# First version of a two-layer graph network (masked attention, then batch-normalised graph convolution) as a five-engine kernel with hand-placed semaphores and weights staged in pieces

A Trainium2 kernel in raw Bass, reviewed for correctness before it was run.

## The reference

~~~python
import numpy as np
import jax
import jax.numpy as jnp
def _softmax(x, axis=-1):
    return jax.nn.softmax(x, axis=axis)
def _gelu(x):
    return jax.nn.gelu(x, approximate=True)
def _silu(x):
    return jax.nn.silu(x)
def _sigmoid(x):
    return jax.nn.sigmoid(x)
def _layernorm(x, axis=-1, eps=1e-05):
    m = jnp.mean(x, axis=axis, keepdims=True)
    v = jnp.var(x, axis=axis, keepdims=True)
    return (x - m) / jnp.sqrt(v + eps)
def _scatter_add(tgt, idx, src, axis=0):
    return tgt.at[idx].add(src)
def _segment_sum(src, seg, n):
    return jax.ops.segment_sum(src, seg, n)
kernel_name = 'mk_gnn_preln_d2_gnn_r8_71c7cb'
def setup_inputs(seed: int=0):
    np.random.seed(seed)
    _w = jnp.asarray
    def _rec_inputs():
        import jax
        import jax.numpy as jnp
        _gk = jax.random.key(seed)
        x = -0.0002928 + 1 * jax.random.normal(jax.random.fold_in(_gk, 1), (1024, 512), jnp.float32)
        src = jax.random.randint(jax.random.fold_in(_gk, 2), (16384,), 0, 1024, jnp.int32)
        dst = jnp.minimum((1024 * jax.random.uniform(jax.random.fold_in(_gk, 3), (16384,)) ** 2.0).astype(jnp.int32), 8191)
        _o = jnp.argsort(dst, stable=True)
        src = src[_o]
        dst = dst[_o]
        return (x, src, dst)
    x, src, dst = _rec_inputs()
    def _L0_gnn_setup():
        import jax, jax.numpy as jnp
        import numpy as np
        NEG = -1000000.0
        key = jax.random.key(seed)
        ks = jax.random.split(key, 8)
        N, D_IN, D_Q, D_K, E = (1024, 512, 512, 512, 32768)
        s = 1.0 / np.sqrt(D_IN)
        return {'x': jax.random.normal(ks[0], (N, D_IN), dtype=jnp.float32), 'edge_index': jax.random.randint(ks[1], (2, E), 0, N, dtype=jnp.int64), 'Wq': jax.random.normal(ks[2], (D_IN, D_Q), dtype=jnp.float32) * s, 'bq': jax.random.normal(ks[3], (D_Q,), dtype=jnp.float32) * 0.01, 'Wk': jax.random.normal(ks[4], (D_IN, D_K), dtype=jnp.float32) * s, 'bk': jax.random.normal(ks[5], (D_K,), dtype=jnp.float32) * 0.01, 'Wv': jax.random.normal(ks[6], (D_IN, D_K), dtype=jnp.float32) * s, 'bv': jax.random.normal(ks[7], (D_K,), dtype=jnp.float32) * 0.01}
    _L0_gnn_all = _L0_gnn_setup()
    _L0_gnn_in = {k: v for k, v in _L0_gnn_all.items() if k in ('Wq', 'bq', 'Wk', 'bk', 'Wv', 'bv')}
    del _L0_gnn_all
    def _L1_gnn_setup():
        import jax, jax.numpy as jnp
        import numpy as np
        N = 1250
        E = 20000
        IN_C = 512
        HID = 512
        OUT_C = 512
        BN_EPS = 1e-05
        key = jax.random.key(seed)
        ks = jax.random.split(key, 8)
        x = jax.random.normal(ks[0], (N, IN_C), dtype=jnp.float32)
        src = jax.random.randint(ks[1], (E,), 0, N)
        off = jax.random.randint(ks[2], (E,), 1, N)
        dst = (src + off) % N
        edge_index = jnp.stack([src, dst]).astype(jnp.int64)
        W1 = jax.random.normal(ks[3], (IN_C, HID), dtype=jnp.float32) * (1.0 / np.sqrt(IN_C))
        b1 = jnp.zeros((HID,), dtype=jnp.float32)
        gamma = jnp.ones((HID,), dtype=jnp.float32)
        beta = jnp.zeros((HID,), dtype=jnp.float32)
        W2 = jax.random.normal(ks[4], (HID, OUT_C), dtype=jnp.float32) * (1.0 / np.sqrt(HID))
        b2 = jnp.zeros((OUT_C,), dtype=jnp.float32)
        return {'x': x, 'W1': W1, 'b1': b1, 'gamma': gamma, 'beta': beta, 'W2': W2, 'b2': b2, 'edge_index': edge_index}
    _L1_gnn_all = _L1_gnn_setup()
    _L1_gnn_in = {k: v for k, v in _L1_gnn_all.items() if k in ('W1', 'b1', 'gamma', 'beta', 'W2', 'b2')}
    del _L1_gnn_all
    return {'x': x, 'src': src, 'dst': dst, 'L0_gnn_Wq': _L0_gnn_in['Wq'], 'L0_gnn_bq': _L0_gnn_in['bq'], 'L0_gnn_Wk': _L0_gnn_in['Wk'], 'L0_gnn_bk': _L0_gnn_in['bk'], 'L0_gnn_Wv': _L0_gnn_in['Wv'], 'L0_gnn_bv': _L0_gnn_in['bv'], 'L1_gnn_W1': _L1_gnn_in['W1'], 'L1_gnn_b1': _L1_gnn_in['b1'], 'L1_gnn_gamma': _L1_gnn_in['gamma'], 'L1_gnn_beta': _L1_gnn_in['beta'], 'L1_gnn_W2': _L1_gnn_in['W2'], 'L1_gnn_b2': _L1_gnn_in['b2']}
def reference(x, src, dst, L0_gnn_Wq, L0_gnn_bq, L0_gnn_Wk, L0_gnn_bk, L0_gnn_Wv, L0_gnn_bv, L1_gnn_W1, L1_gnn_b1, L1_gnn_gamma, L1_gnn_beta, L1_gnn_W2, L1_gnn_b2):
    import jax
    import jax.numpy as jnp
    def _L0_gnn_ref(x, edge_index, Wq, bq, Wk, bk, Wv, bv):
        import jax, jax.numpy as jnp
        import numpy as np
        NEG = -1000000.0
        q = x @ Wq + bq
        k = x @ Wk + bk
        v = x @ Wv + bv
        N = x.shape[0]
        adj = jnp.zeros((N, N), dtype=x.dtype).at[edge_index[0], edge_index[1]].set(1.0)
        a = q @ k.T / jnp.sqrt(jnp.asarray(q.shape[-1], dtype=x.dtype))
        a = a * adj + (1.0 - adj) * NEG
        attn = jax.nn.softmax(a, axis=-1)
        return attn @ v
    def _L1_gnn_ref(x, W1, b1, gamma, beta, W2, b2, edge_index):
        import jax, jax.numpy as jnp
        import numpy as np
        N = 1250
        E = 20000
        IN_C = 512
        HID = 512
        OUT_C = 512
        BN_EPS = 1e-05
        n = x.shape[0]
        loops = jnp.arange(n, dtype=edge_index.dtype)
        src = jnp.concatenate([edge_index[0], loops])
        dst = jnp.concatenate([edge_index[1], loops])
        deg = jax.ops.segment_sum(jnp.ones_like(dst, dtype=x.dtype), dst, num_segments=n)
        dinv = jnp.where(deg > 0, deg ** (-0.5), 0.0)
        w = dinv[src] * dinv[dst]
        def agg(h):
            return jax.ops.segment_sum(w[:, None] * h[dst], src, num_segments=n)
        h = x @ W1 + b1
        h = agg(h)
        mu = jnp.mean(h, axis=0)
        var = jnp.var(h, axis=0)
        h = gamma * (h - mu) * jax.lax.rsqrt(var + BN_EPS) + beta
        h = jax.nn.relu(h)
        h = h @ W2 + b2
        h = agg(h)
        return h
    edge_index = jnp.stack([src, dst])
    h = jnp.maximum(_layernorm(x, axis=-1), 0.0)
    x = x + _L0_gnn_ref(h, edge_index, L0_gnn_Wq, L0_gnn_bq, L0_gnn_Wk, L0_gnn_bk, L0_gnn_Wv, L0_gnn_bv)
    h = jnp.maximum(_layernorm(x, axis=-1), 0.0)
    x = x + _L1_gnn_ref(h, L1_gnn_W1, L1_gnn_b1, L1_gnn_gamma, L1_gnn_beta, L1_gnn_W2, L1_gnn_b2, edge_index)
    return x
_drawn_inputs = setup_inputs
def setup_inputs(seed=0):
    import zlib
    import numpy as np
    out = dict(_drawn_inputs(seed))
    spreads = {'L1_gnn_b1': (0.0, 0.1),
     'L1_gnn_gamma': (1.0, 0.2),
     'L1_gnn_beta': (0.0, 0.1),
     'L1_gnn_b2': (0.0, 0.1)}
    factors = {'L0_gnn_bq': 64.0, 'L0_gnn_bk': 64.0, 'L0_gnn_bv': 6.618}
    for name, (base, spread) in spreads.items():
        noise = np.random.default_rng([zlib.crc32(name.encode()), seed]).standard_normal(out[name].shape)
        drawn = base * np.exp(spread * noise) if base else spread * noise
        out[name] = jnp.asarray(drawn.astype(out[name].dtype))
    for name, factor in factors.items():
        out[name] = (out[name] * factor).astype(out[name].dtype)
    return out
~~~

## The kernel

A first version; none has passed the check yet.

The kernel runs both pre-norm layers on chip. It builds the edge-count matrix from one-hot matmuls, uses it as the attention mask and as the graph-convolution operand, and splits fp32 operands into high and low float32r parts for accurate matmuls. Weights pass through a small shared `stage` buffer, two of the four row blocks at a time; ScalarE writes the high part and GpSimd the low part. The sync engine interleaves these weight loads with the x tiles so that splitting overlaps the count and layernorm phase. Large SBUF regions are reused between phases to fit everything.

~~~python
from contextlib import ExitStack
import concourse.bass as bass
from concourse import mybir
P = 128
N = 1024
D = 512
E = 16384
NT = N // P
KC = D // P
NCH = E // P
HALF = 512
RING = 8
STAGE_K = 2
EXACT = 4096.0
SCALE = float(D) ** -0.5
NEG = -1.0e6
EPS = 1e-5
ALU = mybir.AluOpType
ACT = mybir.ActivationFunctionType
AX = mybir.AxisListType
F32 = mybir.dt.float32
F32R = mybir.dt.float32r
BF16 = mybir.dt.bfloat16
F16 = mybir.dt.float16
I32 = mybir.dt.int32
I16 = mybir.dt.int16
U8 = mybir.dt.uint8
def gnn_kernel(nc, x, src, dst, Wq, bq, Wk, bk, Wv, bv, W1, b1, gamma, beta, W2, b2, out):
    ctx = ExitStack()
    def sb(name, shape, dt, where=ctx):
        return where.enter_context(nc.sbuf_tensor(name, shape, dt))
    def shared(*groups):
        made = []
        for g in groups:
            s = ExitStack()
            made += [sb(name, shape, dt, s) for name, shape, dt in g]
            s.close()
        return made
    def hold(name, kib):
        sb(name, [P, 256 * kib], F32)
    hT, pT, w2, g32 = shared(
        [("hT", [P, 2, KC, N], F32R)],
        [("pT", [P, 2, 2, NT, P], F32R), ("w2", [P, 2, KC, D], F32R)],
        [("g32", [P, KC, N], F32)])
    hold("region_hT", 32)
    wA, x1 = shared([("wA", [P, 2, KC, D], F32R)], [("x1", [P, NT, D], F32)])
    hold("region_wA", 16)
    wB = sb("wB", [P, 2, KC, D], F32R)
    qh, src_oh, dst_oh, adjT, iota, edge_i, edge_f, ecol = shared(
        [("qh", [P, NT, 2, KC * P], F32R)],
        [("src_oh", [P, RING, N], BF16), ("dst_oh", [P, RING, P], BF16), ("adjT", [P, 2, N], BF16),
         ("iota", [P, N], F16), ("edge_i", [P, 2, P], I32), ("edge_f", [P, 2, P], F32),
         ("ecol", [P, 2, NCH], F32)])
    hold("region_qh", 32)
    kT, cnt = shared([("kT", [P, 2, KC, N], F32R)], [("cnt", [P, NT, N], F32R)])
    hold("region_kT", 32)
    v, zT = shared([("v", [P, NT, 2, D], F32R)], [("zT", [P, 2, KC, N], F32R)])
    hold("region_v", 32)
    T = sb("T", [P, 2, N], F32)
    stage = sb("stage", [P, STAGE_K, D], F32)
    cnt16 = sb("cnt16", [P, NT, N], I16)
    adj = sb("adj", [P, NT, N], U8)
    xt = sb("xt", [P, 2, D], F32)
    ht = sb("ht", [P, D], F32)
    hnT, res = shared([("hnT", [P, 2, KC * P], F32R)], [("res", [P, N], F32R)])
    hold("region_hnT", 4)
    vb = sb("vb", [P, 2, D], F32)
    bias_row = sb("bias_row", [P, 2, D], F32)
    ident = sb("ident", [P, P], F32)
    identb = sb("identb", [P, P], BF16)
    zerob = sb("zerob", [P, P], BF16)
    ones = sb("ones", [P, P], F32)
    half_pow = sb("half_pow", [P, NT], F32)
    bcol = sb("bcol", [P, 4, KC], F32)
    lohi = sb("lohi", [1, 2 * NT], I32)
    blk0 = sb("blk0", [P, NT], F32)
    chunk1 = sb("chunk1", [P, 2], F32)
    ext = sb("ext", [P, 2], F32)
    hit = sb("hit", [P, 3, NT], F32)
    span = sb("span", [P, 2, NT], F32)
    spanr = sb("spanr", [P, 2, NT], F32)
    lim = sb("lim", [P, 2, NT], F32)
    lsum = sb("lsum", [P, 4, NT], F32)
    lnc = sb("lnc", [P, 6, NT], F32)
    deg = sb("deg", [P, NT], F32)
    dinv = sb("dinv", [P, NT], F32)
    degm = sb("degm", [P, 4], F32)
    flag = sb("flag", [1, 1], I32)
    smx = sb("smx", [P, 4, NT], F32)
    bnst = sb("bnst", [P, 2, 6], F32)
    bnag = sb("bnag", [P, NT, 2], F32)
    bnc = sb("bnc", [P, 4, KC], F32)
    lnb = sb("lnb", [P, 4, NT], F32)
    ps = ctx.enter_context(nc.psum_tensor("ps", [P, 8, HALF], F32))
    bank = lambda b: ps[:, b, :]
    sem_names = """consts edges_in x_in0 x_in1 w_in stage_hi stage_lo bcol_in bias_in b1_in
    edge_f_ready ecol_ps ecol_ready span_ready span_max bounds_ready onehots onehots_used c_done c16
    adjT_ready adj_ps adj_evac  dinv_ready ln_sum ln_mean ln_sq ln_coef h_ready hT_ps hT_hi hT_lo
    q_ps kq_hi kq_lo v_ps v_tmp v_hi v_lo s_ps mask_set masked top_ready exp_done rinv_ready pT_ps p_hi p_lo
    pv_ps x1_ready bn_ready ln2_coef h2_ready h2T_ps h2T_hi h2T_lo w1_ps h1_tmp h1_hi h1_lo
    diag_ready bc_ps bc_ready cnt_ready agg1_ps g_ready gstat z_coef z_ready z_hi z_lo w2_ps h2b_tmp h2b_hi h2b_lo
    agg2_ps out_ready out_done small pool_small flag_max flag_ready res_ready res_used vb_small""".split()
    S = {n: ctx.enter_context(nc.semaphore(n)) for n in sem_names}
    weights = [(Wk, wA), (Wv, wB), (Wq, wA), (W1, wB), (W2, w2)]
    LOADS = KC // STAGE_K
    block = ctx.enter_context(nc.Block())
    @block.sync
    def _(sp):
        sp.dma_start(edge_i[:, 0, :], dst.rearrange("(c j) -> c j", j=P)).then_inc(S["edges_in"], 16)
        sp.dma_start(edge_i[:, 1, :], src.rearrange("(c j) -> c j", j=P)).then_inc(S["edges_in"], 16)
        def load_x(n):
            if 2 <= n < NT + 2:
                sp.wait_ge(S["h_ready"], n - 1)
            if n >= NT + 2:
                sp.wait_ge(S["x1_ready"], n - NT - 1)
            sp.dma_start(xt[:, n % 2, :], x[(n % NT) * P:(n % NT + 1) * P, :]).then_inc(S[f"x_in{n % 2}"], 16)
        def load_w(i):
            w, _ = weights[i]
            for j in range(LOADS):
                n = i * LOADS + j
                if n:
                    sp.wait_ge(S["stage_hi"], n)
                    sp.wait_ge(S["stage_lo"], n)
                sp.dma_start(stage[:, :, :], w.rearrange("(k p) n -> p k n", p=P)[
                    :, j * STAGE_K:(j + 1) * STAGE_K, :]).then_inc(S["w_in"], 16)
        load_x(0)
        load_x(1)
        for i, b in enumerate((bq, bk, gamma, beta)):
            sp.dma_start(bcol[:, i, :], b.rearrange("(c p) -> p c", p=P),
                         allow_slow_non_contiguous=True).then_inc(S["bcol_in"], 16)
        sp.dma_start(bias_row[:, 0, :], bv.rearrange("(o n) -> o n", o=1).to_broadcast([P, D])).then_inc(S["bias_in"], 16)
        sp.dma_start(bias_row[:, 1, :], b1.rearrange("(o n) -> o n", o=1).to_broadcast([P, D])).then_inc(S["b1_in"], 16)
        for t in range(2, NT):
            load_x(t)
            if t == 2:
                load_w(0)
            if t == 5:
                load_w(1)
        load_w(2)
        for t in range(2):
            load_x(NT + t)
        load_w(3)
        load_w(4)
        sp.wait_ge(S["v_tmp"], NT)
        sp.dma_start(bias_row[:, 0, :], b2.rearrange("(o n) -> o n", o=1).to_broadcast([P, D])).then_inc(S["bias_in"], 16)
        for t in range(2, NT):
            load_x(NT + t)
        for t in range(NT):
            sp.wait_ge(S["out_ready"], t + 1)
            sp.dma_start(out[t * P:(t + 1) * P, :], xt[:, t % 2, :]).then_inc(S["out_done"], 16)
        sp.wait_ge(S["out_done"], 16 * NT)
    @block.gpsimd
    def _(pool):
        def pw(out_, in_, w):
            return pool.tensor_tensor(out_, in_, half_pow[:, 0:w], ALU.pow)
        pool.memset(ident[:, :], 0.0).then_inc(S["small"], 1)
        pool.iota(blk0[:, :], pattern=[[P, NT]], base=0, channel_multiplier=0,
                  allow_small_or_imprecise_dtypes=True)
        pool.iota(chunk1[:, 0:1], pattern=[[0, 1]], base=1, channel_multiplier=1,
                  allow_small_or_imprecise_dtypes=True)
        pool.iota(chunk1[:, 1:2], pattern=[[0, 1]], base=NCH, channel_multiplier=-1,
                  allow_small_or_imprecise_dtypes=True)
        pool.wait_ge(S["small"], 1)
        pool.affine_select(out=ident[:, :], in_=ident[:, :], compare_op=ALU.not_equal, fill=1.0, base=0,
                           pattern=[[-1, P]], channel_multiplier=1).then_inc(S["consts"], 1)
        pool.iota(iota[:, :], pattern=[[1, N]], base=0, channel_multiplier=0,
                  allow_small_or_imprecise_dtypes=True).then_inc(S["consts"], 1)
        pool.wait_ge(S["consts"], 1)
        pool.tensor_copy(identb[:, :], ident[:, :])
        pool.memset(half_pow[:, :], -0.5)
        pool.memset(ones[:, :], 1.0)
        pool.memset(zerob[:, :], 0.0).then_inc(S["consts"], 1)
        pool.wait_ge(S["span_ready"], 1)
        pool.partition_all_reduce(spanr[:, :, :].rearrange("p a b -> p (a b)"),
                                  span[:, :, :].rearrange("p a b -> p (a b)"), P,
                                  bass.bass_isa.ReduceOp.max).then_inc(S["span_max"], 1)
        n_small = [0]
        def step(ins):
            n_small[0] += 1
            ins.then_inc(S["pool_small"], 1)
            pool.wait_ge(S["pool_small"], n_small[0])
        def ln1_mean(t):
            pool.wait_ge(S["ln_sum"], t + 1)
            pool.tensor_scalar(lnc[:, 0, t:t + 1], lsum[:, 0, t:t + 1], -1.0 / D, 0.0, ALU.mult,
                               ALU.add).then_inc(S["ln_mean"], 1)
        def ln1_coef(t):
            pool.wait_ge(S["ln_sq"], t + 1)
            step(pool.tensor_scalar(lnc[:, 1, t:t + 1], lsum[:, 1, t:t + 1], 1.0 / D, EPS, ALU.mult, ALU.add))
            step(pw(lnc[:, 2, t:t + 1], lnc[:, 1, t:t + 1], 1))
            pool.tensor_tensor(lnc[:, 3, t:t + 1], lnc[:, 0, t:t + 1], lnc[:, 2, t:t + 1],
                               ALU.mult).then_inc(S["ln_coef"], 1)
        def split_w(i):
            _, w = weights[i]
            for j in range(LOADS):
                n = i * LOADS + j
                ks = slice(j * STAGE_K, (j + 1) * STAGE_K)
                pool.wait_ge(S["stage_hi"], n + 1)
                pool.tensor_tensor(w[:, 1, ks, :], stage[:, :, :], w[:, 0, ks, :].bitcast(F32),
                                   ALU.subtract).then_inc(S["stage_lo"], 1)
        for t in range(NT):
            ln1_mean(t)
            ln1_coef(t)
            if t == 3:
                split_w(0)
            if t == 6:
                split_w(1)
        pool.wait_ge(S["flag_max"], 1)
        pw(dinv[:, :], deg[:, :], NT).then_inc(S["dinv_ready"], 1)
        pool.partition_all_reduce(degm[:, 2:3], degm[:, 1:2], P,
                                  bass.bass_isa.ReduceOp.max).then_inc(S["flag_max"], 1)
        for t in range(NT):
            if t == 1:
                split_w(2)
            pool.wait_ge(S["v_hi"], t + 1)
            pool.tensor_tensor(v[:, t, 1, :], vb[:, t % 2, :], v[:, t, 0, :].bitcast(F32),
                               ALU.subtract).then_inc(S["v_lo"], 1)
        split_w(3)
        def mask_fill(t):
            if t >= 2:
                pool.wait_ge(S["pT_ps"], t - 1)
            pool.memset(T[:, t % 2, :], NEG / SCALE).then_inc(S["mask_set"], 1)
        def ln2_coef(t):
            pool.wait_ge(S["bn_ready"], t + 1)
            step(pool.tensor_scalar(lnb[:, 0, t:t + 1], bnag[:, t, 1:2], 1.0, EPS, ALU.mult, ALU.add))
            step(pw(lnb[:, 1, t:t + 1], lnb[:, 0, t:t + 1], 1))
            step(pool.tensor_scalar(lnb[:, 2, t:t + 1], bnag[:, t, 0:1], -1.0, 0.0, ALU.mult, ALU.add))
            pool.tensor_tensor(lnb[:, 3, t:t + 1], lnb[:, 2, t:t + 1], lnb[:, 1, t:t + 1],
                               ALU.mult).then_inc(S["ln2_coef"], 1)
        mask_fill(0)
        mask_fill(1)
        split_w(4)
        for t in range(NT):
            ln2_coef(t)
            if t + 2 < NT:
                mask_fill(t + 2)
        for c in range(KC):
            pool.wait_ge(S["gstat"], c + 1)
            step(pool.tensor_scalar(bnc[:, 0, c:c + 1], bnag[:, c, 1:2], 1.0, EPS, ALU.mult, ALU.add))
            step(pw(bnc[:, 1, c:c + 1], bnc[:, 0, c:c + 1], 1))
            if c == 0:
                pool.wait_ge(S["bcol_in"], 64)
            step(pool.tensor_tensor(bnc[:, 2, c:c + 1], bnc[:, 1, c:c + 1], bcol[:, 2, c:c + 1], ALU.mult))
            step(pool.tensor_tensor(bnc[:, 0, c:c + 1], bnag[:, c, 0:1], bnc[:, 2, c:c + 1], ALU.mult))
            pool.tensor_tensor(bnc[:, 3, c:c + 1], bcol[:, 3, c:c + 1], bnc[:, 0, c:c + 1],
                               ALU.subtract).then_inc(S["z_coef"], 1)
    @block.scalar
    def _(act):
        def split_w(i):
            _, w = weights[i]
            for j in range(LOADS):
                n = i * LOADS + j
                act.wait_ge(S["w_in"], 16 * (n + 1))
                act.activation(w[:, 0, j * STAGE_K:(j + 1) * STAGE_K, :], stage[:, :, :],
                               ACT.Copy).then_inc(S["stage_hi"], 1)
        def hT_hi(t):
            act.wait_ge(S["hT_ps"], t + 1)
            act.activation(hT[:, 0, :, t * P:(t + 1) * P],
                           bank(4 + t % 2).rearrange("p (k n) -> p k n", k=KC), ACT.Copy).then_inc(S["hT_hi"], 1)
        def adj_out(b):
            act.wait_ge(S["adj_ps"], b + 1)
            act.activation(adj[:, :, b * P:(b + 1) * P],
                           bank(6 + b % 2).bitcast(BF16).rearrange("p (s n) -> p s n", s=NT),
                           ACT.Copy).then_inc(S["adj_evac"], 1)
        for t in range(NT):
            act.wait_ge(S[f"x_in{t % 2}"], 16 * (t // 2 + 1))
            if t >= 1:
                act.wait_ge(S["hT_ps"], t)
            act.activation(ht[:, :], xt[:, t % 2, :], ACT.Copy,
                           accum_out=lsum[:, 0, t:t + 1]).then_inc(S["ln_sum"], 1)
            if t >= 2:
                adj_out(t - 2)
            act.wait_ge(S["ln_mean"], t + 1)
            act.activation(ht[:, :], xt[:, t % 2, :], ACT.Square, bias=lnc[:, 0, t:t + 1],
                           accum_out=lsum[:, 1, t:t + 1]).then_inc(S["ln_sq"], 1)
            if t >= 1:
                hT_hi(t - 1)
            act.wait_ge(S["ln_coef"], t + 1)
            act.activation(ht[:, :], xt[:, t % 2, :], ACT.Relu, bias=lnc[:, 3, t:t + 1],
                           scale=lnc[:, 2, t:t + 1]).then_inc(S["h_ready"], 1)
            act.wait_ge(S["c_done"], t + 1)
            act.activation(cnt16[:, t, :], ps[:, 2 * (t % 2):2 * (t % 2) + 2, :].rearrange("p a n -> p (a n)"),
                           ACT.Copy, accum_out=deg[:, t:t + 1]).then_inc(S["c16"], 1)
            if t == 3:
                split_w(0)
            if t == 6:
                split_w(1)
        hT_hi(NT - 1)
        adj_out(NT - 2)
        adj_out(NT - 1)
        def kq_hi(g, dest, bias):
            act.wait_ge(S["q_ps"], g + 1)
            act.activation(dest, bank(4 + g % 4), ACT.Identity, bias=bias).then_inc(S["kq_hi"], 1)
        act.wait_ge(S["bcol_in"], 64)
        for g in range(2 * KC):
            n, c = divmod(g, KC)
            kq_hi(g, kT[:, 0, c, n * HALF:(n + 1) * HALF], bcol[:, 1, c:c + 1])
        for t in range(NT):
            if t == 1:
                act.wait_ge(S["q_ps"], 2 * KC)
                split_w(2)
            act.wait_ge(S["v_tmp"], t + 1)
            act.activation(v[:, t, 0, :], vb[:, t % 2, :], ACT.Copy).then_inc(S["v_hi"], 1)
        for g in range(2 * KC):
            n, c = divmod(g, KC)
            kq_hi(2 * KC + g, qh[:, 4 * n:4 * n + 4, 0, c * P:(c + 1) * P], bcol[:, 0, c:c + 1])
        act.wait_ge(S["v_ps"], NT)
        split_w(3)
        act.wait_ge(S["q_ps"], 4 * KC)
        split_w(4)
        def softmax_exp(t):
            act.wait_ge(S["top_ready"], t + 1)
            act.activation(T[:, t % 2, :], T[:, t % 2, :], ACT.Exp, bias=smx[:, 1, t:t + 1], scale=SCALE,
                           accum_out=smx[:, 2, t:t + 1]).then_inc(S["exp_done"], 1)
        def p_hi(t):
            act.wait_ge(S["pT_ps"], t + 1)
            if t >= 2:
                act.wait_ge(S["pv_ps"], t - 1)
            act.activation(pT[:, t % 2, 0, :, :], ps[:, 4:6, :].rearrange("p a (k n) -> p (a k) n", n=P),
                           ACT.Copy).then_inc(S["p_hi"], 1)
        def h2_relu(t):
            act.wait_ge(S["ln2_coef"], t + 1)
            if t >= 1:
                act.wait_ge(S["h2T_ps"], t)
            act.activation(ht[:, :], x1[:, t, :], ACT.Relu, bias=lnb[:, 3, t:t + 1],
                           scale=lnb[:, 1, t:t + 1]).then_inc(S["h2_ready"], 1)
        def h2T_hi(t):
            act.wait_ge(S["h2T_ps"], t + 1)
            if t >= 1:
                act.wait_ge(S["w1_ps"], t)
            act.activation(hnT[:, 0, :], bank(7), ACT.Copy).then_inc(S["h2T_hi"], 1)
        def h1_hi(t):
            act.wait_ge(S["h1_tmp"], t + 1)
            act.activation(qh[:, t, 0, :], vb[:, t % 2, :], ACT.Copy, scale=dinv[:, t:t + 1]).then_inc(S["h1_hi"], 1)
        act.wait_ge(S["dinv_ready"], 1)
        for i in range(NT + 2):
            if i >= 2:
                h2_relu(i - 2)
                h2T_hi(i - 2)
            if 1 <= i <= NT:
                p_hi(i - 1)
            if i < NT:
                softmax_exp(i)
            if i >= 2:
                h1_hi(i - 2)
        act.wait_ge(S["s_ps"], NT)
        for b in range(NT):
            act.activation(cnt[:, b, :], cnt16[:, b, :], ACT.Copy).then_inc(S["cnt_ready"], 1)
        act.wait_ge(S["bc_ps"], 1)
        act.activation(T[:, 1, :], ps[:, 0:2, :].rearrange("p a n -> p (a n)"), ACT.Copy).then_inc(S["bc_ready"], 1)
        for c in range(KC):
            act.wait_ge(S["z_coef"], c + 1)
            act.activation(g32[:, c, :], g32[:, c, :], ACT.Relu, bias=bnc[:, 3, c:c + 1],
                           scale=bnc[:, 2, c:c + 1]).then_inc(S["z_ready"], 1)
            act.wait_ge(S["z_ready"], c + 1)
            act.activation(zT[:, 0, c, :], g32[:, c, :], ACT.Copy).then_inc(S["z_hi"], 1)
        for t in range(NT):
            act.wait_ge(S["h2b_tmp"], t + 1)
            act.activation(qh[:, t, 0, :], vb[:, t % 2, :], ACT.Copy, scale=dinv[:, t:t + 1]).then_inc(S["h2b_hi"], 1)
    @block.vector
    def _(dve):
        n_small = [0]
        def step(ins):
            n_small[0] += 1
            ins.then_inc(S["vb_small"], 1)
            dve.wait_ge(S["vb_small"], n_small[0])
        dve.wait_ge(S["edges_in"], 32)
        dve.tensor_copy(edge_f[:, :, :], edge_i[:, :, :]).then_inc(S["edge_f_ready"], 1)
        dve.wait_ge(S["edge_f_ready"], 1)
        dve.tensor_reduce(ext[:, 0:1], edge_f[:, 0, :], AX.X, ALU.min)
        step(dve.tensor_reduce(ext[:, 1:2], edge_f[:, 0, :], AX.X, ALU.max))
        dve.wait_ge(S["consts"], 3)
        dve.tensor_scalar(hit[:, 0, :], blk0[:, :], ext[:, 1:2], None, ALU.is_le)
        step(dve.tensor_scalar(hit[:, 1, :], blk0[:, :], float(P - 1), ext[:, 0:1], ALU.add, ALU.is_ge))
        step(dve.tensor_tensor(hit[:, 2, :], hit[:, 0, :], hit[:, 1, :], ALU.mult))
        dve.tensor_scalar(span[:, 0, :], hit[:, 2, :], chunk1[:, 0:1], None, ALU.mult)
        dve.tensor_scalar(span[:, 1, :], hit[:, 2, :], chunk1[:, 1:2], None, ALU.mult).then_inc(S["span_ready"], 1)
        dve.wait_ge(S["ecol_ps"], 1)
        dve.tensor_copy(ecol[:, :, :], bank(6)[:, 0:2 * P].rearrange("p (a n) -> p a n", a=2)).then_inc(S["ecol_ready"], 1)
        dve.wait_ge(S["span_max"], 1)
        step(dve.tensor_scalar(lim[0:1, 0, :], spanr[0:1, 1, :], -1.0, float(NCH), ALU.mult, ALU.add))
        step(dve.tensor_scalar(lim[0:1, 0, :], lim[0:1, 0, :], float(NCH - 1), None, ALU.min))
        step(dve.scalar_tensor_tensor(out=lim[0:1, 1, :], in0=lim[0:1, 0, :], scalar=1.0, in1=spanr[0:1, 0, :],
                                      op0=ALU.add, op1=ALU.max))
        dve.tensor_copy(lohi[0:1, :], lim[0:1, :, :].rearrange("p a b -> p (a b)")).then_inc(S["bounds_ready"], 1)
        dve.wait_ge(S["bounds_ready"], 1)
        dve.wait_ge(S["ecol_ready"], 1)
        def adj_cols(b):
            dve.wait_ge(S["c16"], b + 1)
            if b >= 2:
                dve.wait_ge(S["adj_ps"], b - 1)
            dve.tensor_scalar(adjT[:, b % 2, :], cnt16[:, b, :], 1.0, None, ALU.min).then_inc(S["adjT_ready"], 1)
            dve.wait_ge(S["adjT_ready"], b + 1)
            dve.tensor_tensor(cnt16[:, b, b * P:(b + 1) * P], cnt16[:, b, b * P:(b + 1) * P], identb[:, :], ALU.add)
        def hT_lo(t):
            dve.wait_ge(S["hT_hi"], t + 1)
            dve.tensor_tensor(hT[:, 1, :, t * P:(t + 1) * P], bank(4 + t % 2).rearrange("p (k n) -> p k n", k=KC),
                              hT[:, 0, :, t * P:(t + 1) * P].bitcast(F32), ALU.subtract).then_inc(S["hT_lo"], 1)
        made = dve.alloc_register("made")
        dve.reg_mov(made, 0)
        for b in range(NT):
            first = dve.value_load(lohi[0:1, b:b + 1], min_val=0, max_val=NCH - 1)
            end = dve.value_load(lohi[0:1, NT + b:NT + b + 1], min_val=1, max_val=NCH)
            with dve.Fori(first, end) as c:
                k = dve.snap(made, min_val=0, max_val=NT * NCH)
                slot = k & (RING - 1)
                dve.wait_ge(S["onehots_used"], k)
                dve.tensor_scalar(src_oh[:, bass.ds(slot, 1), :].rearrange("p a n -> p (a n)"), iota[:, :],
                                  ecol[:, 1, bass.ds(c, 1)], None, ALU.is_equal)
                dve.tensor_scalar(dst_oh[:, bass.ds(slot, 1), :].rearrange("p a n -> p (a n)"),
                                  iota[:, b * P:(b + 1) * P], ecol[:, 0, bass.ds(c, 1)], None,
                                  ALU.is_equal).then_inc(S["onehots"], 1)
                dve.reg_add(made, made, 1)
            if b >= 1:
                adj_cols(b - 1)
                hT_lo(b - 1)
        adj_cols(NT - 1)
        hT_lo(NT - 1)
        step(dve.tensor_scalar(deg[:, :], deg[:, :], 1.0, None, ALU.add))
        dve.tensor_reduce(degm[:, 1:2], deg[:, :], AX.X, ALU.max).then_inc(S["flag_max"], 1)
        dve.wait_ge(S["flag_max"], 1)
        dve.wait_ge(S["flag_max"], 2)
        step(dve.tensor_scalar(degm[0:1, 3:4], degm[0:1, 2:3], EXACT, None, ALU.is_gt))
        dve.tensor_copy(flag[0:1, 0:1], degm[0:1, 3:4]).then_inc(S["flag_ready"], 1)
        def kq_lo(g, dest, hi, bias, parts=None):
            dve.wait_ge(S["kq_hi"], g + 1)
            src_ = bank(4 + g % 4)
            if parts:
                src_ = src_.rearrange("p (t n) -> p t n", t=parts)
            dve.scalar_tensor_tensor(out=dest, in0=src_, scalar=bias, in1=hi.bitcast(F32), op0=ALU.add,
                                     op1=ALU.subtract).then_inc(S["kq_lo"], 1)
        for g in range(2 * KC):
            n, c = divmod(g, KC)
            kq_lo(g, kT[:, 1, c, n * HALF:(n + 1) * HALF], kT[:, 0, c, n * HALF:(n + 1) * HALF], bcol[:, 1, c:c + 1])
        dve.wait_ge(S["bias_in"], 16)
        for t in range(NT):
            dve.wait_ge(S["v_ps"], t + 1)
            if t >= 2:
                dve.wait_ge(S["v_lo"], t - 1)
            dve.tensor_tensor(vb[:, t % 2, :], bank(t % 4), bias_row[:, 0, :], ALU.add).then_inc(S["v_tmp"], 1)
        for g in range(2 * KC):
            n, c = divmod(g, KC)
            at = lambda part: qh[:, 4 * n:4 * n + 4, part, c * P:(c + 1) * P]
            kq_lo(2 * KC + g, at(1), at(0), bcol[:, 0, c:c + 1], parts=4)
        def mask_and_max(t):
            dve.wait_ge(S["mask_set"], t + 1)
            dve.wait_ge(S["s_ps"], t + 1)
            dve.copy_predicated(T[:, t % 2, :], adj[:, t, :],
                                ps[:, 2 * (t % 2):2 * (t % 2) + 2, :].rearrange("p a n -> p (a n)")
                                ).then_inc(S["masked"], 1)
            dve.wait_ge(S["masked"], t + 1)
            step(dve.tensor_reduce(smx[:, 0, t:t + 1], T[:, t % 2, :], AX.X, ALU.max))
            dve.tensor_scalar(smx[:, 1, t:t + 1], smx[:, 0, t:t + 1], -SCALE, None, ALU.mult).then_inc(S["top_ready"], 1)
        def p_lo(t):
            dve.wait_ge(S["p_hi"], t + 1)
            dve.tensor_tensor(pT[:, t % 2, 1, :, :], ps[:, 4:6, :].rearrange("p a (k n) -> p (a k) n", n=P),
                              pT[:, t % 2, 0, :, :].bitcast(F32), ALU.subtract).then_inc(S["p_lo"], 1)
            dve.wait_ge(S["exp_done"], t + 1)
            dve.reciprocal(smx[:, 3, t:t + 1], smx[:, 2, t:t + 1]).then_inc(S["rinv_ready"], 1)
        def residual(t):
            n = NT + t
            dve.wait_ge(S[f"x_in{n % 2}"], 16 * (n // 2 + 1))
            dve.wait_ge(S["rinv_ready"], t + 1)
            dve.wait_ge(S["pv_ps"], t + 1)
            dve.scalar_tensor_tensor(out=x1[:, t, :], in0=bank(6), scalar=smx[:, 3, t:t + 1], in1=xt[:, n % 2, :],
                                     op0=ALU.mult, op1=ALU.add).then_inc(S["x1_ready"], 1)
            dve.wait_ge(S["x1_ready"], t + 1)
            step(dve.bn_stats(bnst[:, 0, :], x1[:, t, :]))
            dve.bn_aggr(bnag[:, t, :], bnst[:, 0:1, :]).then_inc(S["bn_ready"], 1)
            dve.wait_ge(S["bn_ready"], t + 1)
        def h2T_lo(t):
            dve.wait_ge(S["h2T_hi"], t + 1)
            dve.tensor_tensor(hnT[:, 1, :], bank(7), hnT[:, 0, :].bitcast(F32), ALU.subtract).then_inc(S["h2T_lo"], 1)
        def h1_out(t):
            dve.wait_ge(S["w1_ps"], t + 1)
            dve.tensor_tensor(vb[:, t % 2, :], bank(7), bias_row[:, 1, :], ALU.add).then_inc(S["h1_tmp"], 1)
            dve.wait_ge(S["h1_hi"], t + 1)
            dve.scalar_tensor_tensor(out=qh[:, t, 1, :], in0=vb[:, t % 2, :], scalar=dinv[:, t:t + 1],
                                     in1=qh[:, t, 0, :].bitcast(F32), op0=ALU.mult,
                                     op1=ALU.subtract).then_inc(S["h1_lo"], 1)
        dve.wait_ge(S["b1_in"], 16)
        for i in range(NT + 2):
            if i >= 2:
                h2T_lo(i - 2)
            if 1 <= i <= NT:
                p_lo(i - 1)
            if i < NT:
                mask_and_max(i)
            if i >= 2:
                h1_out(i - 2)
            if 1 <= i <= NT:
                residual(i - 1)
        def z_lo(c):
            dve.wait_ge(S["z_hi"], c + 1)
            dve.tensor_tensor(zT[:, 1, c, :], g32[:, c, :], zT[:, 0, c, :].bitcast(F32),
                              ALU.subtract).then_inc(S["z_lo"], 1)
        for b in range(NT):
            ins = dve.tensor_scalar(T[:, 0, b * P:(b + 1) * P], ident[:, :], dinv[:, b:b + 1], None, ALU.mult)
        ins.then_inc(S["diag_ready"], 1)
        dve.wait_ge(S["bc_ready"], 1)
        for c in range(KC):
            for n in range(2):
                g = 2 * c + n
                dve.wait_ge(S["agg1_ps"], g + 1)
                dve.tensor_tensor(g32[:, c, n * HALF:(n + 1) * HALF], bank(g % 4 + 2),
                                  T[:, 1, n * HALF:(n + 1) * HALF], ALU.mult).then_inc(S["g_ready"], 1)
                dve.wait_ge(S["g_ready"], g + 1)
                step(dve.bn_stats(bnst[:, n, :], g32[:, c, n * HALF:(n + 1) * HALF]))
            dve.bn_aggr(bnag[:, c, :], bnst[:, :, :]).then_inc(S["gstat"], 1)
            dve.wait_ge(S["gstat"], c + 1)
            if c >= 1:
                z_lo(c - 1)
        z_lo(KC - 1)
        dve.wait_ge(S["bias_in"], 32)
        for t in range(NT):
            dve.wait_ge(S["w2_ps"], t + 1)
            dve.tensor_tensor(vb[:, t % 2, :], bank(t % 2), bias_row[:, 0, :], ALU.add).then_inc(S["h2b_tmp"], 1)
            dve.wait_ge(S["h2b_hi"], t + 1)
            dve.scalar_tensor_tensor(out=qh[:, t, 1, :], in0=vb[:, t % 2, :], scalar=dinv[:, t:t + 1],
                                     in1=qh[:, t, 0, :].bitcast(F32), op0=ALU.mult,
                                     op1=ALU.subtract).then_inc(S["h2b_lo"], 1)
        for t in range(NT):
            dve.wait_ge(S["agg2_ps"], t + 1)
            if t >= 2:
                dve.wait_ge(S["out_done"], 16 * (t - 1))
            dve.scalar_tensor_tensor(out=xt[:, t % 2, :], in0=bank(2 + t % 2), scalar=dinv[:, t:t + 1],
                                     in1=x1[:, t, :], op0=ALU.mult, op1=ALU.add).then_inc(S["out_ready"], 1)
    @block.tensor
    def _(pe):
        def three(out_, stat, mov, first, last):
            pe.matmul(out_, stat(1), mov(0), start=first, stop=False)
            pe.matmul(out_, stat(0), mov(1), start=False, stop=False)
            return pe.matmul(out_, stat(0), mov(0), start=False, stop=last)
        pe.wait_ge(S["consts"], 3)
        pe.wait_ge(S["edge_f_ready"], 1)
        for i in range(2):
            m = pe.transpose(bank(6)[:, i * P:(i + 1) * P], edge_f[:, i, :], ident[:, :])
        m.then_inc(S["ecol_ps"], 1)
        def hT_turn(t):
            pe.wait_ge(S["h_ready"], t + 1)
            if t >= 2:
                pe.wait_ge(S["hT_lo"], t - 1)
            for k in range(KC):
                m = pe.transpose(bank(4 + t % 2)[:, k * P:(k + 1) * P], ht[:, k * P:(k + 1) * P], ident[:, :])
            m.then_inc(S["hT_ps"], 1)
        def adj_turn(b):
            pe.wait_ge(S["adjT_ready"], b + 1)
            if b >= 2:
                pe.wait_ge(S["adj_evac"], b - 1)
            for s in range(NT):
                m = pe.transpose(bank(6 + b % 2).bitcast(BF16)[:, s * P:(s + 1) * P],
                                 adjT[:, b % 2, s * P:(s + 1) * P], identb[:, :])
            m.then_inc(S["adj_ps"], 1)
        pe.wait_ge(S["ecol_ready"], 1)
        pe.wait_ge(S["bounds_ready"], 1)
        pe.sem_inc(S["onehots_used"], RING - 1)
        used = pe.alloc_register("used")
        pe.reg_mov(used, 0)
        for b in range(NT):
            if b >= 2:
                pe.wait_ge(S["c16"], b - 1)
            for n in range(2):
                pe.matmul(ps[:, 2 * (b % 2) + n, 0:32], zerob[:, :], zerob[:, 0:32], start=True, stop=False,
                          skip_group_check=True)
            first = pe.value_load(lohi[0:1, b:b + 1], min_val=0, max_val=NCH - 1)
            end = pe.value_load(lohi[0:1, NT + b:NT + b + 1], min_val=1, max_val=NCH)
            with pe.Fori(first, end) as c:
                k = pe.snap(used, min_val=0, max_val=NT * NCH)
                slot = k & (RING - 1)
                pe.wait_ge(S["onehots"], k + 1)
                for n in range(2):
                    m = pe.matmul(ps[:, 2 * (b % 2) + n, :],
                                  dst_oh[:, bass.ds(slot, 1), :].rearrange("p a n -> p (a n)"),
                                  src_oh[:, bass.ds(slot, 1), n * HALF:(n + 1) * HALF].rearrange("p a n -> p (a n)"),
                                  start=False, stop=False, skip_group_check=True)
                m.then_inc(S["onehots_used"], 1)
                pe.reg_add(used, used, 1)
            for n in range(2):
                m = pe.matmul(ps[:, 2 * (b % 2) + n, 0:32], zerob[:, :], zerob[:, 0:32], start=False, stop=True,
                              skip_group_check=True)
            m.then_inc(S["c_done"], 1)
            hT_turn(b)
            if b >= 1:
                adj_turn(b - 1)
        adj_turn(NT - 1)
        pe.wait_ge(S["adj_evac"], NT)
        pe.wait_ge(S["hT_lo"], NT)
        pe.wait_ge(S["c16"], NT)
        def kq_group(g, wpart, n, c):
            if g >= 4:
                pe.wait_ge(S["kq_lo"], g - 3)
            for k in range(KC):
                m = three(bank(4 + g % 4), lambda a: wpart[:, a, k, c * P:(c + 1) * P],
                          lambda a: hT[:, a, k, n * HALF:(n + 1) * HALF], k == 0, k == KC - 1)
            m.then_inc(S["q_ps"], 1)
        pe.wait_ge(S["stage_lo"], LOADS)
        for g in range(2 * KC):
            kq_group(g, wA, g // KC, g % KC)
        pe.wait_ge(S["stage_lo"], 2 * LOADS)
        for t in range(NT):
            if t >= 4:
                pe.wait_ge(S["v_tmp"], t - 3)
            for k in range(KC):
                m = three(bank(t % 4), lambda a: hT[:, a, k, t * P:(t + 1) * P], lambda a: wB[:, a, k, :],
                          k == 0, k == KC - 1)
            m.then_inc(S["v_ps"], 1)
        pe.wait_ge(S["stage_lo"], 3 * LOADS)
        for g in range(2 * KC):
            kq_group(2 * KC + g, wA, g // KC, g % KC)
        def scores(t):
            if t == 0:
                pe.wait_ge(S["kq_lo"], 3 * KC)
                pe.wait_ge(S["v_tmp"], NT)
            if t == 4:
                pe.wait_ge(S["kq_lo"], 4 * KC)
            if t >= 2:
                pe.wait_ge(S["masked"], t - 1)
            for n in range(2):
                for k in range(KC):
                    m = three(bank(2 * (t % 2) + n), lambda a: qh[:, t, a, k * P:(k + 1) * P],
                              lambda a: kT[:, a, k, n * HALF:(n + 1) * HALF], k == 0, k == KC - 1)
            m.then_inc(S["s_ps"], 1)
        def p_turn(t):
            pe.wait_ge(S["exp_done"], t + 1)
            if t == 0:
                pe.wait_ge(S["kq_lo"], 4 * KC)
            if t >= 1:
                pe.wait_ge(S["p_lo"], t)
            for k in range(NT):
                m = pe.transpose(ps[:, 4 + k // 4, (k % 4) * P:(k % 4 + 1) * P], T[:, t % 2, k * P:(k + 1) * P],
                                 ident[:, :])
            m.then_inc(S["pT_ps"], 1)
        def weighted_v(t):
            pe.wait_ge(S["p_lo"], t + 1)
            if t == 0:
                pe.wait_ge(S["v_lo"], NT)
            if t >= 1:
                pe.wait_ge(S["x1_ready"], t)
            for k in range(NT):
                m = three(bank(6), lambda a: pT[:, t % 2, a, k, :], lambda a: v[:, k, a, :], k == 0, k == NT - 1)
            m.then_inc(S["pv_ps"], 1)
        def h2_turn(t):
            pe.wait_ge(S["h2_ready"], t + 1)
            if t >= 1:
                pe.wait_ge(S["h1_tmp"], t)
            for k in range(KC):
                m = pe.transpose(bank(7)[:, k * P:(k + 1) * P], ht[:, k * P:(k + 1) * P], ident[:, :])
            m.then_inc(S["h2T_ps"], 1)
        def times_w1(t):
            pe.wait_ge(S["h2T_lo"], t + 1)
            if t == 0:
                pe.wait_ge(S["stage_lo"], 4 * LOADS)
            for k in range(KC):
                m = three(bank(7), lambda a: hnT[:, a, k * P:(k + 1) * P], lambda a: wB[:, a, k, :],
                          k == 0, k == KC - 1)
            m.then_inc(S["w1_ps"], 1)
        for i in range(NT + 2):
            if i < NT:
                scores(i)
            if i >= 2:
                h2_turn(i - 2)
            if 1 <= i <= NT:
                p_turn(i - 1)
            if i >= 2:
                times_w1(i - 2)
            if 1 <= i <= NT:
                weighted_v(i - 1)
        pe.wait_ge(S["diag_ready"], 1)
        for n in range(2):
            m = pe.matmul(bank(n), ones[:, :], T[:, 0, n * HALF:(n + 1) * HALF], start=True, stop=True)
        m.then_inc(S["bc_ps"], 1)
        pe.wait_ge(S["h1_lo"], NT)
        for g in range(2 * KC):
            c, n = divmod(g, 2)
            if g >= 4:
                pe.wait_ge(S["g_ready"], g - 3)
            for d in range(NT):
                if g == 0:
                    pe.wait_ge(S["cnt_ready"], d + 1)
                for a in (1, 0):
                    m = pe.matmul(bank(g % 4 + 2), qh[:, d, a, c * P:(c + 1) * P],
                                  cnt[:, d, n * HALF:(n + 1) * HALF], start=(d == 0 and a == 1),
                                  stop=(d == NT - 1 and a == 0))
            m.then_inc(S["agg1_ps"], 1)
        pe.wait_ge(S["stage_lo"], 5 * LOADS)
        pe.wait_ge(S["z_lo"], KC)
        pe.wait_ge(S["bc_ready"], 1)
        for t in range(NT):
            if t >= 2:
                pe.wait_ge(S["h2b_tmp"], t - 1)
            for k in range(KC):
                m = three(bank(t % 2), lambda a: zT[:, a, k, t * P:(t + 1) * P], lambda a: w2[:, a, k, :],
                          k == 0, k == KC - 1)
            m.then_inc(S["w2_ps"], 1)
        for t in range(NT):
            if t >= 2:
                pe.wait_ge(S["out_ready"], t - 1)
            for d in range(NT):
                if t == 0:
                    pe.wait_ge(S["h2b_lo"], d + 1)
                for a in (1, 0):
                    m = pe.matmul(bank(2 + t % 2), cnt[:, d, t * P:(t + 1) * P], qh[:, d, a, :],
                                  start=(d == 0 and a == 1), stop=(d == NT - 1 and a == 0))
            m.then_inc(S["agg2_ps"], 1)
    ctx.close()
_INS = ["x", "src", "dst", "L0_gnn_Wq", "L0_gnn_bq", "L0_gnn_Wk", "L0_gnn_bk", "L0_gnn_Wv", "L0_gnn_bv",
        "L1_gnn_W1", "L1_gnn_b1", "L1_gnn_gamma", "L1_gnn_beta", "L1_gnn_W2", "L1_gnn_b2"]
def kernel(**inputs):
    import numpy as np
    import concourse.bacc as bacc
    from concourse.bass_utils import run_bass_kernel_spmd
    nc = bacc.Bacc("TRN2", target_bir_lowering=False, num_devices=1, dynamic_dma_scratch_size=1024)
    arrays, args = {}, []
    for name in _INS:
        a = np.ascontiguousarray(inputs[name])
        arrays[name + "_in"] = a
        args.append(nc.dram_tensor(name + "_in", a.shape, mybir.dt.from_np(a.dtype), kind="ExternalInput").ap())
    args.append(nc.dram_tensor("out_0", (N, D), F32, kind="ExternalOutput").ap())
    gnn_kernel(nc, *args)
    r = run_bass_kernel_spmd(nc, [arrays], core_ids=[0])
    return r.results[0]["out_0"]
~~~

## The check

The check is the build for the chip, then a run in the instruction-level simulator with its race detector on. The run must end, and the outputs must be finite and agree with the reference within bounds. The ways it can end:

A. it passes
B. a data race: two accesses to the same memory (SBUF, PSUM or DRAM) that nothing orders, a PSUM bank conflict among them
C. a semaphore race: a wait that different increments can meet, or an increment or clear that is not ordered with a wait and can change what the wait sees
D. deadlock or hang: instructions wait on each other for ever, whether the build finds the cycle, the simulator stops, or the run times out
E. NaN or inf turns up in an output or on the way
F. wrong values: finite, but they differ from the reference by more than the check allows
G. a read of memory that was never written or still holds another tile's data, or an access out of bounds
H. the build refuses the kernel: no space, an operand or instruction that the hardware rules do not allow, or a check of the builder such as low-precision accumulation
I. the chip stops the program with an error

## The review, before the run

**Load queue against its consumers (highest risk).** `LOADS = KC // STAGE_K` is 4 // 2 = 2, so each weight takes two DMAs through one `stage` buffer. `load_w` guards reuse with `if n:` and waits for `stage_hi` and `stage_lo` to reach n.

The sync engine is one in-order stream, so its order matters:
- It issues `load_x(0)`, `load_x(1)`, the bias loads, then `load_x(2)` after `h_ready` >= 1.
- At `t == 2` it runs `load_w(0)`. DMA n=0 has no wait. DMA n=1 waits for `stage_hi` >= 1 and `stage_lo` >= 1.
- `load_x(3)` comes only in the next trip, after both DMAs of `load_w(0)`.

The only increments of `stage_hi` are in ScalarE's `split_w`. Its first call is `if t == 3: split_w(0)`, at the end of the trip for t=3. That trip opens with `act.wait_ge(S[f"x_in{t % 2}"], 16 * (t // 2 + 1))`, which is `x_in1` >= 32. `load_x(1)` gives 16, and only `load_x(3)` gives the second 16.

SP therefore waits for `stage_hi` 1, ScalarE waits for `x_in1` 32, and each needs the other's next instruction. Nothing else increments either semaphore.

GpSimd cannot break the cycle. Its `ln1_mean(3)` needs `ln_sum` 4, and its own `split_w(0)` also follows t=3. PE then stops in `hT_turn(3)` on `h_ready` 4, and DVE stops later on `c16`.

The same shape recurs at `t == 5`: DMA n=3 needs `stage_hi` 3 from the split after t=6, while `load_x(6)` is queued behind it. With one DMA per weight the order would work, since n=0 would not block and n=1 would need only the split after t=3. From `load_w(2)` onward no x tile stands between the staged halves and their splits.

**Can anything fail before that point?**
- SBUF: the six large regions total 160 KiB; with `T`, `cnt16`, `adj`, `xt`, the biases and the small tiles the sum is about 217 KiB per partition. The SBUF page of the Trainium skill gives 224 KiB active, and the DMA scratch is set to 1 KiB. It fits.
- One-hot ring: PE credits `RING - 1` = 7. Production k waits for `onehots_used` >= k, so slot k-8 has been consumed. Trip counts match because both engines load the same `lohi`, and `end` is at least `first + 1`.
- Count banks 0–3: the zero matmul with `start=True` clears the whole bank's written bits, the loop writes all 512 columns, and PE waits for `c16` b-1 before reuse.
- Banks 4/5: `hT_lo` follows `hT_hi`, and PE waits for `hT_lo` t-1. The two readers are ordered.
- Banks 6/7: `ecol_ready` precedes the first adjacency transpose, and `adj_evac` guards reuse.
- `ht`: the Copy, Square and Relu writes are separated by the `ln_mean` and `ln_coef` round trips; the next tile waits for `hT_ps`.
- `xt`: each reload waits for the matching `h_ready` or `x1_ready`; semaphores are split by parity, so one DMA per semaphore is in flight.
- `edges_in`, `bcol_in`: waited only at their full totals, 32 and 64.
- `adjT`: reuse waits for `adj_ps` b-1; the diagonal add to `cnt16` follows `adjT_ready`.
- dtypes: fp16 `iota` holds 0..1023 exactly; bf16 one-hots are exact; the bf16 transposes write a bf16 view of the bank.

**Later phases, not reached.** `flag_max` has two writers, but the GpSimd increment follows its wait on the DVE one. `split_w(4)` writes `w2` over `hT` only after `q_ps` 16. The high/low splitting looks adequate numerically.

**Least trust:** the sync block's `for t in range(2, NT)` loop with `load_w(0)` and `load_w(1)` inside it.

The remaining doubt is a builder refusal of some call, or a race reported in the first three tiles.

Chances: A 1%, B 2%, C 1%, D 90%, E 0.5%, F 0.5%, G 1%, H 3.5%, I 0.5%.

Forecast: D

## The result

The version deadlocked.

~~~text
DeadlockException: Deadlock detected!
simulate(): machine quiescent with 18 timeline(s) still parked — deadlock:
  core 0 I-180: parked on SemWait { wait: SyncWait { sync_type: semaphore, id: 124, ant_name: Some("ln_sum"), wait_mode: sem_ge_imm, wait_value: Some(4), wait_reg: None }, receive_overhead_ns: 35 }
  core 0 I-182: parked on DeviceAcquire { device: Engine { engine: Pool, component: WAIT_STAGE }, role: OTHER, parts: DeviceParts { mask: 65535, mode: 0 } }
  core 0 I-184: parked on DeviceAcquire { device: Engine { engine: Pool, component: WAIT_STAGE }, role: OTHER, parts: DeviceParts { mask: 65535, mode: 0 } }
  core 0 I-186: parked on DeviceAcquire { device: Engine { engine: Pool, component: WAIT_STAGE }, role: OTHER, parts: DeviceParts { mask: 65535, mode: 0 } }
  core 0 I-1888: parked on SemWait { wait: SyncWait { sync_type: semaphore, id: 128, ant_name: Some("h_ready"), wait_mode: sem_ge_imm, wait_value: Some(4), wait_reg: None }, receive_overhead_ns: 12 }
  core 0 I-188: parked on DeviceAcquire { device: Engine { engine: Pool, component: WAIT_STAGE }, role: OTHER, parts: DeviceParts { mask: 65535, mode: 0 } }
  core 0 I-190: parked on DeviceAcquire { device: Engine { engine: Pool, component: WAIT_STAGE }, role: OTHER, parts: DeviceParts { mask: 65535, mode: 0 } }
  core 0 I-192: parked on DeviceAcquire { device: Engine { engine: Pool, component: WAIT_STAGE }, role: OTHER, parts: DeviceParts { mask: 65535, mode: 0 } }
  core 0 I-194: parked on DeviceAcquire { device: Engine { engine: Pool, component: WAIT_STAGE }, role: OTHER, parts: DeviceParts { mask: 65535, mode: 0 } }
  core 0 I-196: parked on DeviceAcquire { device: Engine { engine: Pool, component: WAIT_STAGE }, role: OTHER, parts: DeviceParts { mask: 65535, mode: 0 } }
  core 0 I-204: parked on DeviceAcquire { device: Engine { engine: Pool, component: ISSUE_QUEUE }, role: OTHER, parts: DeviceParts { mask: 65535, mode: 0 } }
  core 0 I-412: parked on SemWait { wait: SyncWait { sync_type: semaphore, id: 103, ant_name: Some("x_in1"), wait_mode: sem_ge_imm, wait_value: Some(32), wait_reg: None }, receive_overhead_ns: 4 }
  core 0 I-66: parked on SemWait { wait: SyncWait { sync_type: semaphore, id: 105, ant_name: Some("stage_hi"), wait_mode: sem_ge_imm, wait_value: Some(1), wait_reg: None }, receive_overhead_ns: 0 }
  core 0 I-965: parked on SemWait { wait: SyncWait { sync_type: semaphore, id: 130, ant_name: Some("hT_hi"), wait_mode: sem_ge_imm, wait_value: Some(3), wait_reg: None }, receive_overhead_ns: 7 }
  core 0 I-96
~~~

## The repair

A later version passed the same check. Against the failing version:

~~~diff
--- before.py
+++ after.py
@@ -99,7 +99,7 @@
     q_ps kq_hi kq_lo v_ps v_tmp v_hi v_lo s_ps mask_set masked top_ready exp_done rinv_ready pT_ps p_hi p_lo
     pv_ps x1_ready bn_ready ln2_coef h2_ready h2T_ps h2T_hi h2T_lo w1_ps h1_tmp h1_hi h1_lo
     diag_ready bc_ps bc_ready cnt_ready agg1_ps g_ready gstat z_coef z_ready z_hi z_lo w2_ps h2b_tmp h2b_hi h2b_lo
-    agg2_ps out_ready out_done small pool_small flag_max flag_ready res_ready res_used vb_small""".split()
+    agg2_ps out_ready out_done0 out_done1 small pool_small flag_max flag_ready res_ready res_used vb_small""".split()
     S = {n: ctx.enter_context(nc.semaphore(n)) for n in sem_names}
     weights = [(Wk, wA), (Wv, wB), (Wq, wA), (W1, wB), (W2, w2)]
     LOADS = KC // STAGE_K
@@ -132,9 +132,9 @@
         sp.dma_start(bias_row[:, 1, :], b1.rearrange("(o n) -> o n", o=1).to_broadcast([P, D])).then_inc(S["b1_in"], 16)
         for t in range(2, NT):
             load_x(t)
-            if t == 2:
+            if t == 3:
                 load_w(0)
-            if t == 5:
+            if t == 6:
                 load_w(1)
         load_w(2)
         for t in range(2):
@@ -147,8 +147,9 @@
             load_x(NT + t)
         for t in range(NT):
             sp.wait_ge(S["out_ready"], t + 1)
-            sp.dma_start(out[t * P:(t + 1) * P, :], xt[:, t % 2, :]).then_inc(S["out_done"], 16)
-        sp.wait_ge(S["out_done"], 16 * NT)
+            sp.dma_start(out[t * P:(t + 1) * P, :], xt[:, t % 2, :]).then_inc(S[f"out_done{t % 2}"], 16)
+        for u in range(2):
+            sp.wait_ge(S[f"out_done{u}"], 16 * NT // 2)
     @block.gpsimd
     def _(pool):
         def pw(out_, in_, w):
@@ -521,7 +522,7 @@
         for t in range(NT):
             dve.wait_ge(S["agg2_ps"], t + 1)
             if t >= 2:
-                dve.wait_ge(S["out_done"], 16 * (t - 1))
+                dve.wait_ge(S[f"out_done{t % 2}"], 16 * (t // 2))
             dve.scalar_tensor_tensor(out=xt[:, t % 2, :], in0=bank(2 + t % 2), scalar=dinv[:, t:t + 1],
                                      in1=x1[:, t, :], op0=ALU.mult, op1=ALU.add).then_inc(S["out_ready"], 1)
     @block.tensor
~~~

## Which parts matter

Each of these was run through the same check:

- only the part of the repair at lines 135 to 137 (from `if t == 2:`) of the failing version: failed with a semaphore race ("SemaphoreRace: DVE (I-1597) waits for semaphore $177 out_done >= 16, which can be met by SP (I-121) (incremented it to 16) and also by SP (I-123) (incremented it to 32): on hardware the wait may pass after either.")
- the repair without its part at lines 135 to 137 (from `if t == 2:`) of the failing version: deadlocked, as before

## Why

The cycle lies between the sync engine and ScalarE, around the second staged half of the first weight.

**Code order on the sync engine.** In the loop `for t in range(2, NT)`, trip t=2 runs `load_x(2)` and then, under `if t == 2:`, `load_w(0)`. With `LOADS` = 2 that call issues two DMAs through `stage`. The first has n=0 and no wait. Before the second, n=1, stands `sp.wait_ge(S["stage_hi"], n)`. Trip t=3, which holds `load_x(3)`, comes after that wait.

**Code order on ScalarE.** Trip t=3 opens with `act.wait_ge(S[f"x_in{t % 2}"], 16 * (t // 2 + 1))`, that is `x_in1` >= 32. Its last step is `if t == 3:` `split_w(0)`. That call makes the first increment of `stage_hi` anywhere in the kernel.

**The cycle.** `load_x(1)` brings `x_in1` to 16, and only `load_x(3)` brings it to 32. The sync engine holds `load_x(3)` behind a wait for `stage_hi` 1. ScalarE holds that increment behind a wait for `x_in1` 32. The tool lists both: `stage_hi` with `wait_value: Some(1)` and `x_in1` with `wait_value: Some(32)`.

The other named waits follow from it:
- `ln_sum` 4 is GpSimd's `ln1_mean(3)`. The entries parked on Pool's `WAIT_STAGE` and `ISSUE_QUEUE` fit instructions held up behind it.
- `h_ready` 4 is TensorE's `hT_turn(3)`.
- `hT_hi` 3 is VectorE's `hT_lo(2)`, because ScalarE runs `hT_hi(2)` inside trip t=3.

**What cures it.** The repair moves the calls to `if t == 3:` and `if t == 6:`. Now `load_x(3)` is issued before `load_w(0)`, so ScalarE can finish trip 3 and split the first half. GpSimd then splits its low part, and the sync engine issues the second half. This removes the cycle and is a cure.

By the code, `load_w(1)` had the same shape. Its n=3 waited for `stage_hi` 3, while ScalarE's trip 6 needed `load_x(6)`, still behind it. Moving only one of the two calls was not run.

The runs of parts decide the rest. Without these lines the kernel deadlocks as before, so the `out_done` lines have nothing to do with the deadlock.

**A second fault behind the first.** With only these lines, the run fails with a semaphore race on `out_done`. The stores for t=0 and t=1 can be in flight together on one semaphore. VectorE at t=2 waits for `out_done` >= 16 before it writes `xt[:, 0, :]` again, and either store can supply that count.

Splitting it into `out_done0` and `out_done1`, waited at `16 * (t // 2)`, leaves one store in flight per semaphore: store t is issued only after `out_ready`, which follows the wait for store t-2. This is a cure as well. The Trainium skill's page "DMA: Bandwidth & Descriptors" says that two DMAs in flight on one semaphore can satisfy a wait before the earlier one has landed.

**Not settled.** The printed list of parked timelines is cut off. Whether `load_w(1)` would have hung by itself rests on the code alone.

## On a chip

The deadlock would hang a chip too: the two waits stand in fixed order in two in-order instruction streams, `stage_hi` is raised only by ScalarE instructions that come after its wait, and `x_in1` passes 16 only through loads that the sync engine issues after its own wait. This rests on the code and on the Trainium skill's page "Debugging Trainium Hangs", which gives an unsatisfiable set of semaphore waits as a cause of hangs; no chip run is shown.

## The review in hindsight

The review named the cause and the letter. The deciding step was to follow the sync engine as one stream, turn `if n:` into a wait for `stage_hi` 1 at n=1, and find the only producer at the end of ScalarE's trip t=3, behind `x_in1` >= 32. The tool printed those two waits.

One detail was wrong: "DVE stops later on `c16`". VectorE stopped on `hT_hi` 3. ScalarE finishes trip t=2 and so raises `c16` to 3, which lets `adj_cols(2)` pass. `hT_lo(2)` then needs `hT_hi(2)`, which sits inside the blocked trip.

The review also missed the second fault. Its line "semaphores are split by parity, so one DMA per semaphore is in flight" is true of `x_in0` and `x_in1`. But `xt` is also the source of the output stores, and those share a single `out_done`. The line `dve.wait_ge(S["out_done"], 16 * (t - 1))` showed it: at t=2 it asks for 16 while two stores may be outstanding. The short paragraph on later phases, "not reached", left this unexamined. It did not affect the first failure.

## What to carry to other kernels

When one load is cut into several DMAs through a single staging buffer, every piece after the first waits for a consumer, so everything queued behind it in that engine's stream waits too. For each such wait, find the increment that meets it and check that nothing that increment needs, directly or through other engines, stands later in the loader's own stream. Then count the DMAs that can be in flight on each semaphore, for stores as well as loads: more than one means that a partial count does not say which has finished. A deadlock can hide such a race until it is removed, as it did here.
